# Chunk resets of the selective scan carried by delta, scan/product semaphores regrouped, more state products on VectorE, x1T evacuation moved to ScalarE

A Trainium2 kernel in raw Bass, reviewed for correctness before it was run.

## The reference

~~~python
import numpy as np
import jax
import jax.numpy as jnp
def _softmax(x, axis=-1):
    return jax.nn.softmax(x, axis=axis)
def _gelu(x):
    return jax.nn.gelu(x, approximate=True)
def _silu(x):
    return jax.nn.silu(x)
def _sigmoid(x):
    return jax.nn.sigmoid(x)
def _layernorm(x, axis=-1, eps=1e-05):
    m = jnp.mean(x, axis=axis, keepdims=True)
    v = jnp.var(x, axis=axis, keepdims=True)
    return (x - m) / jnp.sqrt(v + eps)
def _scatter_add(tgt, idx, src, axis=0):
    return tgt.at[idx].add(src)
def _segment_sum(src, seg, n):
    return jax.ops.segment_sum(src, seg, n)
kernel_name = 'mk_decoder_postln_d1_seqx_r4_25ef60'
def setup_inputs(seed: int=0):
    np.random.seed(seed)
    _w = jnp.asarray
    def _rec_inputs():
        import jax
        import jax.numpy as jnp
        _rk = jax.random.key(seed)
        x = -0.0002928 + 1 * jax.random.normal(jax.random.fold_in(_rk, 1), (32, 256, 256), jnp.float32)
        _lenS = 256 - jax.random.randint(jax.random.fold_in(_rk, 7), (32,), 0, max(1, 256 // 4) + 1, jnp.int32)
        _lenS2 = 256 - jax.random.randint(jax.random.fold_in(_rk, 8), (32,), 0, max(1, 256 // 4) + 1, jnp.int32)
        _ctx_1024P = jax.random.normal(jax.random.fold_in(_rk, 11), (32, 16, 256), jnp.float32)
        _ctx_1024c = jax.random.dirichlet(jax.random.fold_in(_rk, 511), 0.3 * jnp.ones((16,), jnp.float32), (32, 256))
        _ctx_1024t = jnp.einsum('bsk,bkd->bsd', _ctx_1024c, _ctx_1024P)
        _ctx_1024t = _ctx_1024t * jax.lax.rsqrt(jnp.mean(jnp.square(_ctx_1024t)) + 1e-12) * 0.953939
        ctx_1024 = -1.39393e-06 + 0.999914 * (_ctx_1024t + 0.3 * jax.random.normal(jax.random.fold_in(_rk, 611), (32, 256, 256), jnp.float32))
        return (x, ctx_1024)
    x, ctx_1024 = _rec_inputs()
    def _L0_attn_setup():
        import jax, jax.numpy as jnp
        import numpy as np
        CHUNK = 64
        key = jax.random.key(seed)
        ks = jax.random.split(key, 8)
        d_model, d_inner, n_state, dt_rank, k = (256, 512, 16, 64, 3)
        B, L = (2, 256)
        s = 0.02
        return {'x': jax.random.normal(ks[0], (B, L, d_model), jnp.float32), 'W_in': jax.random.normal(ks[1], (2 * d_inner, d_model), jnp.float32) * s, 'b_in': jnp.zeros((2 * d_inner,), jnp.float32), 'conv_w': jax.random.normal(ks[2], (d_inner, 1, k), jnp.float32) * s, 'conv_b': jnp.zeros((d_inner,), jnp.float32), 'W_x': jax.random.normal(ks[3], (dt_rank + 2 * n_state, d_inner), jnp.float32) * s, 'W_dt': jax.random.normal(ks[4], (d_inner, dt_rank), jnp.float32) * s, 'b_dt': jnp.zeros((d_inner,), jnp.float32), 'A_log': jax.random.normal(ks[5], (d_inner, n_state), jnp.float32), 'W_out': jax.random.normal(ks[6], (d_model, d_inner), jnp.float32) * s, 'b_out': jnp.zeros((d_model,), jnp.float32)}
    _L0_attn_all = _L0_attn_setup()
    _L0_attn_in = {k: v for k, v in _L0_attn_all.items() if k in ('W_in', 'b_in', 'conv_w', 'conv_b', 'W_x', 'W_dt', 'b_dt', 'A_log', 'W_out', 'b_out')}
    del _L0_attn_all
    def _L0_xattn_setup():
        import jax, jax.numpy as jnp
        import numpy as np
        D_MODEL = 256
        N_HEADS = 16
        D_K = D_MODEL // N_HEADS
        key = jax.random.key(seed)
        ks = jax.random.split(key, 11)
        B, S = (2, 512)
        scale = 1.0 / np.sqrt(D_MODEL)
        return {'query': jax.random.normal(ks[0], (B, S, D_MODEL), jnp.float32), 'key': jax.random.normal(ks[1], (B, S, D_MODEL), jnp.float32), 'value': jax.random.normal(ks[2], (B, S, D_MODEL), jnp.float32), 'w_q': jax.random.normal(ks[3], (D_MODEL, D_MODEL), jnp.float32) * scale, 'b_q': jnp.zeros((D_MODEL,), jnp.float32), 'w_k': jax.random.normal(ks[4], (D_MODEL, D_MODEL), jnp.float32) * scale, 'b_k': jnp.zeros((D_MODEL,), jnp.float32), 'w_v': jax.random.normal(ks[5], (D_MODEL, D_MODEL), jnp.float32) * scale, 'b_v': jnp.zeros((D_MODEL,), jnp.float32), 'w_o': jax.random.normal(ks[6], (D_MODEL, D_MODEL), jnp.float32) * scale, 'b_o': jnp.zeros((D_MODEL,), jnp.float32)}
    _L0_xattn_all = _L0_xattn_setup()
    _L0_xattn_in = {k: v for k, v in _L0_xattn_all.items() if k in ('w_q', 'b_q', 'w_k', 'b_k', 'w_v', 'b_v', 'w_o', 'b_o')}
    del _L0_xattn_all
    def _L0_ffn_setup():
        import jax, jax.numpy as jnp
        import numpy as np
        D_MODEL = 256
        D_FF = 704
        N_EXPERTS = 8
        key = jax.random.key(seed)
        k_in, k1, k2, k3 = jax.random.split(key, 4)
        scale = 0.02
        inputs = jax.random.normal(k_in, (4, N_EXPERTS * 512, D_MODEL), dtype=jnp.float32)
        w1 = jax.random.normal(k1, (N_EXPERTS, D_MODEL, D_FF), dtype=jnp.float32) * scale
        w3 = jax.random.normal(k3, (N_EXPERTS, D_MODEL, D_FF), dtype=jnp.float32) * scale
        w2 = jax.random.normal(k2, (N_EXPERTS, D_FF, D_MODEL), dtype=jnp.float32) * scale
        return {'inputs': inputs, 'w1': w1, 'w3': w3, 'w2': w2}
    _L0_ffn_all = _L0_ffn_setup()
    _L0_ffn_in = {k: v for k, v in _L0_ffn_all.items() if k in ('w1', 'w3', 'w2')}
    del _L0_ffn_all
    return {'x': x, 'ctx_1024': ctx_1024, 'L0_attn_W_in': _L0_attn_in['W_in'], 'L0_attn_b_in': _L0_attn_in['b_in'], 'L0_attn_conv_w': _L0_attn_in['conv_w'], 'L0_attn_conv_b': _L0_attn_in['conv_b'], 'L0_attn_W_x': _L0_attn_in['W_x'], 'L0_attn_W_dt': _L0_attn_in['W_dt'], 'L0_attn_b_dt': _L0_attn_in['b_dt'], 'L0_attn_A_log': _L0_attn_in['A_log'], 'L0_attn_W_out': _L0_attn_in['W_out'], 'L0_attn_b_out': _L0_attn_in['b_out'], 'L0_xattn_w_q': _L0_xattn_in['w_q'], 'L0_xattn_b_q': _L0_xattn_in['b_q'], 'L0_xattn_w_k': _L0_xattn_in['w_k'], 'L0_xattn_b_k': _L0_xattn_in['b_k'], 'L0_xattn_w_v': _L0_xattn_in['w_v'], 'L0_xattn_b_v': _L0_xattn_in['b_v'], 'L0_xattn_w_o': _L0_xattn_in['w_o'], 'L0_xattn_b_o': _L0_xattn_in['b_o'], 'L0_ffn_w1': _L0_ffn_in['w1'], 'L0_ffn_w3': _L0_ffn_in['w3'], 'L0_ffn_w2': _L0_ffn_in['w2']}
def reference(x, ctx_1024, L0_attn_W_in, L0_attn_b_in, L0_attn_conv_w, L0_attn_conv_b, L0_attn_W_x, L0_attn_W_dt, L0_attn_b_dt, L0_attn_A_log, L0_attn_W_out, L0_attn_b_out, L0_xattn_w_q, L0_xattn_b_q, L0_xattn_w_k, L0_xattn_b_k, L0_xattn_w_v, L0_xattn_b_v, L0_xattn_w_o, L0_xattn_b_o, L0_ffn_w1, L0_ffn_w3, L0_ffn_w2):
    import jax
    import jax.numpy as jnp
    def _L0_attn_ref(x, W_in, b_in, conv_w, conv_b, W_x, W_dt, b_dt, A_log, W_out, b_out):
        import jax, jax.numpy as jnp
        import numpy as np
        CHUNK = 64
        Bsz, L, _ = x.shape
        d_inner, n_state = A_log.shape
        dt_rank = W_dt.shape[1]
        k = conv_w.shape[-1]
        xr = x @ W_in.T + b_in
        xc, res = jnp.split(xr, 2, axis=-1)
        h = jnp.transpose(xc, (0, 2, 1))
        h = jax.lax.conv_general_dilated(h, conv_w, window_strides=(1,), padding=[(k - 1, 0)], dimension_numbers=('NCH', 'OIH', 'NCH'), feature_group_count=d_inner)
        h = h + conv_b[None, :, None]
        u = jax.nn.silu(jnp.transpose(h, (0, 2, 1)))
        xp = u @ W_x.T
        dlt, Bm, Cm = jnp.split(xp, [dt_rank, dt_rank + n_state], axis=-1)
        delta = jax.nn.softplus(dlt @ W_dt.T + b_dt)
        A = -jnp.exp(A_log)
        dA = jnp.exp(jnp.einsum('bld,dn->bldn', delta, A))
        dBu = jnp.einsum('bld,bln,bld->bldn', delta, Bm, u)
        nc = L // CHUNK
        dA_c = dA.reshape(Bsz, nc, CHUNK, d_inner, n_state).transpose(2, 0, 1, 3, 4)
        dBu_c = dBu.reshape(Bsz, nc, CHUNK, d_inner, n_state).transpose(2, 0, 1, 3, 4)
        C_c = Cm.reshape(Bsz, nc, CHUNK, n_state).transpose(2, 0, 1, 3)
        def step(carry, inp):
            a, bu, c = inp
            carry = a * carry + bu
            y = jnp.einsum('bkdn,bkn->bkd', carry, c)
            return (carry, y)
        init = jnp.zeros((Bsz, nc, d_inner, n_state), x.dtype)
        _, ys = jax.lax.scan(step, init, (dA_c, dBu_c, C_c))
        y = ys.transpose(1, 2, 0, 3).reshape(Bsz, L, d_inner)
        y = y * jax.nn.silu(res)
        return y @ W_out.T + b_out
    def _L0_xattn_ref(query, key, value, w_q, b_q, w_k, b_k, w_v, b_v, w_o, b_o):
        import jax, jax.numpy as jnp
        import numpy as np
        D_MODEL = 256
        N_HEADS = 16
        D_K = D_MODEL // N_HEADS
        B, S, _ = query.shape
        def proj(x, w, b):
            y = jnp.einsum('bsd,ed->bse', x, w) + b
            return y.reshape(B, -1, N_HEADS, D_K).transpose(0, 2, 1, 3)
        q = proj(query, w_q, b_q)
        k = proj(key, w_k, b_k)
        v = proj(value, w_v, b_v)
        scores = jnp.einsum('bhqd,bhkd->bhqk', q, k) / np.sqrt(D_K)
        attn = jax.nn.softmax(scores, axis=-1)
        out = jnp.einsum('bhqk,bhkd->bhqd', attn, v)
        out = out.transpose(0, 2, 1, 3).reshape(B, S, D_MODEL)
        out = jnp.einsum('bsd,ed->bse', out, w_o) + b_o
        return out
    def _L0_ffn_ref(inputs, w1, w3, w2):
        import jax, jax.numpy as jnp
        import numpy as np
        D_MODEL = 256
        D_FF = 704
        N_EXPERTS = 8
        B, T, D = inputs.shape
        E = w1.shape[0]
        C = T // E
        x = inputs.reshape(B, E, C, D)
        gate = jnp.einsum('becd,edf->becf', x, w1)
        up = jnp.einsum('becd,edf->becf', x, w3)
        h = jax.nn.silu(gate) * up
        out = jnp.einsum('becf,efd->becd', h, w2)
        return out.reshape(B, T, D)
    x = _layernorm(x + _L0_attn_ref(x, L0_attn_W_in, L0_attn_b_in, L0_attn_conv_w, L0_attn_conv_b, L0_attn_W_x, L0_attn_W_dt, L0_attn_b_dt, L0_attn_A_log, L0_attn_W_out, L0_attn_b_out), axis=-1)
    x = _layernorm(x + _L0_xattn_ref(x, ctx_1024, ctx_1024, L0_xattn_w_q, L0_xattn_b_q, L0_xattn_w_k, L0_xattn_b_k, L0_xattn_w_v, L0_xattn_b_v, L0_xattn_w_o, L0_xattn_b_o), axis=-1)
    x = _layernorm(x + _L0_ffn_ref(x, L0_ffn_w1, L0_ffn_w3, L0_ffn_w2), axis=-1)
    return x
_drawn_inputs = setup_inputs
def setup_inputs(seed=0):
    import zlib
    import numpy as np
    out = dict(_drawn_inputs(seed))
    spreads = {'L0_attn_b_in': (0.0, 0.8),
     'L0_attn_conv_b': (0.0, 0.8),
     'L0_attn_b_dt': (0.0, 0.8),
     'L0_attn_b_out': (0.0, 0.1),
     'L0_xattn_b_q': (0.0, 0.405),
     'L0_xattn_b_k': (0.0, 0.8),
     'L0_xattn_b_v': (0.0, 0.1),
     'L0_xattn_b_o': (0.0, 0.1)}
    factors = {'L0_attn_W_in': 8.0,
     'L0_attn_conv_w': 8.0,
     'L0_attn_W_x': 8.0,
     'L0_attn_W_dt': 8.0,
     'L0_attn_A_log': 8.0,
     'L0_attn_W_out': 8.0}
    for name, (base, spread) in spreads.items():
        noise = np.random.default_rng([zlib.crc32(name.encode()), seed]).standard_normal(out[name].shape)
        drawn = base * np.exp(spread * noise) if base else spread * noise
        out[name] = jnp.asarray(drawn.astype(out[name].dtype))
    for name, factor in factors.items():
        out[name] = (out[name] * factor).astype(out[name].dtype)
    return out
~~~

## The kernel before

This version passed the check below.

Parts that the change does not touch are left out, as marked.

~~~python
import math
from contextlib import ExitStack
import numpy as np
import concourse.bass as bass
from concourse import mybir
F32 = mybir.dt.float32
F32R = mybir.dt.float32r
ALU = mybir.AluOpType
ACT = mybir.ActivationFunctionType
AX = mybir.AxisListType
P = 128
B, L, D = 32, 256, 256
DI, NS, RANK, TAPS = 512, 16, 64, 3
CH = 64
NCH = L // CH
ND = DI // P
KD = D // P
TT = L // P
H, DK = 16, 16
HG = 4
NG = H // HG
SK = 96
E, FF = 8, 704
FT = (FF + P - 1) // P
FL = FF - (FT - 1) * P
FU = FF + 2 * FL
EC = L // E
ET = B * EC
EJ = ET // P
ND_PS = 4
EPS = 1e-5
CT = 32
NU = DI // CT
QS = 4
NDA = 3
NB = 3
NH = 7
RP = 4
HC_DVE = [(1, 0), (1, 1), (4, 1), (5, 0), (5, 1), (6, 1), (8, 0), (9, 1), (10, 0), (10, 1), (14, 1)]
HC_POOL = [t for t in range(NU) if (t, 0) not in HC_DVE or (t, 1) not in HC_DVE]
NPROB = 5
NX = 4
BC = 2 * P
ARENA = (NH + NB + 4 + RP) * QS * L
EXP_LN = "natural_log_exp_and_others"
SLOTS = 16
O_CONV = 1
O_GATE = 2
O_SILU = 9
O_XP = 9
O_DT = 10
O_SP = 10
O_REP = 13
O_SCAN = 17
O_OUT = 36
O_N1 = 40
O_K = 31
O_X1T = 40
O_Q = 43
O_V = 44
O_LD = 48
O_S = 48
O_MT = 52
O_E = 57
O_PV = 61
O_ON = 63
O_ONT = 78
O_OF = 80
O_N2 = 82
O_X2T = 94
LATE_S = (B - 2) * H + 2
LATE_ST = (B - 2) * H - 6
# ... lines 73 to 106 left out
class Shared:
    def __init__(self, nc, ctx, io, x2_dram, x2T_dram):
        self.io, self.x2_dram, self.x2T_dram = io, x2_dram, x2T_dram
        self.ident = ctx.enter_context(nc.sbuf_tensor("ident", [P, P], F32))
        self.arena = ctx.enter_context(nc.sbuf_tensor("arena", [P, ARENA], F32))
# ... lines 112 to 115 left out
        self.x, self.xT, self.w13_in, self.w2_in = ([ctx.enter_context(nc.semaphore(f"{n}_loaded_{i}")) for i in range(2)]
                                           for n in ("x2", "x2T", "w13", "w2"))
        self.x2_st = [ctx.enter_context(nc.semaphore(f"x2_stored_{i}")) for i in range(2)]
        self.x2T_st = ctx.enter_context(nc.semaphore("x2T_stored"))
        self.last = ctx.enter_context(nc.semaphore("last_columns_ready"))
# ... lines 121 to 144 left out
def mixers(nc, io, x2_dram, scratch, shared):
    q_dram, k_dram, m_dram, d_dram, w_dram, bc_dram = scratch
    with ExitStack() as ctx:
        def sb(name, shape, dt=F32):
            return ctx.enter_context(nc.sbuf_tensor(name, shape, dt))
        def sem(name):
            return ctx.enter_context(nc.semaphore(name))
# ... lines 152 to 188 left out
        m_rows = sb("m_rows", [HG * TT, 2, 2, P], F32R)
        probs = sb("probs", [P, NPROB, TT, L])
        oT = sb("oT", [P, 2, L])
        rsum = sb("rsum", [P, TT, HG])
        on = sb("on", [P, TT, D])
        onT = x1T
        x2T = sb("x2T_batch", [P, KD, L])
        def bank(name, shape):
            return ctx.enter_context(nc.psum_tensor(name, shape, F32))
        dA = [bank(f"dA_ps{i}", [P, 2, NCH, CH]) for i in range(NDA)]
        y_ps = bank("y_ps", [P, L + P])
        a_ps = bank("a_ps", [P, 2, L])
        f_ps = bank("f_ps", [P, 2, L])
        s_ps = bank("s_ps", [P, TT, L])
        st_ps = bank("st_ps", [P, TT, L])
        def scores_bank(n):
            spare = dA[0][:].rearrange("p q c t -> p q (c t)")
            return spare if n >= LATE_S and n % 2 else s_ps[:]
        def scores_T_bank(n):
            spare = dA[1][:].rearrange("p q c t -> p q (c t)")
            return spare if n >= LATE_ST and n % 2 else st_ps[:]
        s_conv_ld, s_bias_ld = sem("conv_weights_loaded"), sem("bias_loaded")
        s_const = sem("weights_loaded")
        s_front = sem("front_weights_loaded")
        s_const_p = sem("const_set_pool")
        s_const_v = sem("const_set_dve")
        s_const_a = sem("const_set_act")
        s_xT, s_ctxT, s_xtok = sem("xT_loaded"), sem("ctxT_loaded"), sem("x_tok_loaded")
        s_conv_mm, s_conv = sem("conv_done"), sem("conv_evacuated")
        s_gate_mm, s_gate = sem("gate_done"), sem("gate_evacuated")
        s_gsilu, s_u = sem("gate_silu_done"), sem("u_ready")
        s_xp_mm, s_xp = sem("x_proj_done"), sem("x_proj_evacuated")
        s_bc_st = sem("bc_in_dram")
        s_bc = [sem(f"bc_replicated_{i}") for i in range(2)]
        s_dt_mm, s_delta, s_w = sem("dt_proj_done"), sem("delta_ready"), sem("w_ready")
        s_d_st, s_w_st = sem("delta_in_dram"), sem("w_in_dram")
        s_rep = [sem(f"delta_w_replicated_{i}") for i in range(NU // 4)]
        s_dA, s_dBu = sem("dA_ready"), sem("dBu_ready")
        s_scan, s_scan_v = [sem(f"half_{i}_scanned") for i in range(2)], sem("scan_done_in_psum")
        s_hC, s_hC_v = sem("hC_done_pool"), sem("hC_done_dve")
        s_sum = sem("states_summed")
        s_g = sem("gated")
        s_out_mm = sem("out_proj_done")
        s_r1, s_st1, s_mv1, s_ln1 = sem("residual1"), sem("stats1"), sem("moments1"), sem("ln1_steps")
        s_x1 = sem("x1_ready")
        s_x1T_mm, s_x1T = sem("x1T_transposed"), sem("x1T_ready")
        s_q_mm, s_q_hi, s_q_lo = sem("q_done"), sem("q_high"), sem("q_low")
        s_k_mm, s_k_hi, s_k_lo = sem("k_done"), sem("k_high"), sem("k_low")
# ... lines 237 to 252 left out
        odd = h[:, 3, 0, 0:1]
        rows, row_scales = (h[:, i].rearrange("p q t -> p (q t)")[:, 0:BC + 2 * L] for i in (1, 2))
        bias_parts = [(odd, "odd"), (rows, "rows"), (row_scales, "row_scales"), (a_neg[:], "a_log")]
        front_weights = [(w_x[:], "w_x"), (w_dt[:], "w_dt"), (w_gate[:], "w_gate")]
        weights = [
            (sel[:], "sel"), (w_out[:], "w_out"),
            (w_k[:], "w_k"), (ident[:], "ident"), (w_q[:], "w_q"), (w_v[:], "w_v"), (w_o[:], "w_o"),
        ]
        N_WEIGHTS = len(weights)
        N_ROWS = 3 + NDA
        N_CONV = 5 + NDA + TAPS * KD
        N_SET = N_CONV + 2
        STACK_DMAS = 9
        X2_DMAS = P // EC
        block = ctx.enter_context(nc.Block())
        @block.sync
        def _(sp):
            for tile, name in bias_parts:
                sp.dma_start(tile, io[name]).then_inc(s_bias_ld, 16)
            sp.dma_start(w_xc.rearrange("p q t -> p (q t)"), io["w_xc"]).then_inc(s_conv_ld, 16)
            sp.dma_start(conv_rows, io["conv_rows"].partition_broadcast(P)).then_inc(s_conv_ld, 16)
            def load_weights():
                for tile, name in front_weights:
                    sp.dma_start(tile, io[name]).then_inc(s_front, 16)
                sp.wait_ge(s_const_v, N_SET)
                for tile, name in weights:
                    sp.dma_start(tile, io[name]).then_inc(s_const, 16)
                sp.wait_ge(s_const_p, 4)
            def load_x(b):
                src = of_batch(io["xT"], b)
                wait_all(sp, (s_conv_mm, ND, b.back(1), ND), (s_gate_mm, ND, b.back(1), ND))
                sp.dma_start(xT[:, :, TAPS - 1:], src).then_inc(s_xT, 16)
                if not b.back(1):
                    load_weights()
            def bc_load(b):
                wait_all(sp, (s_bc_st, 16, b, 16), (s_hC, len(HC_POOL), b.back(2), len(HC_POOL)),
                         (s_hC_v, len(HC_DVE), b.back(2), len(HC_DVE)))
                rows = bc_dram[b.par].rearrange("(j a q) t -> j (a q t)", j=4, a=2)
                for j in range(4):
                    dst = bc_r[CT * j:CT * (j + 1), b.par].rearrange("p a q t -> p (a q t)")
                    sp.dma_start(dst, rows[j].partition_broadcast(CT)).then_inc(s_bc[b.par], 16)
            def delta_store(b):
                wait_all(sp, (s_delta, 2, b, 2), *[(s, 128, b.back(2), 128) for s in s_rep])
                sp.dma_start(d_dram[b.par], delta[:].rearrange("p k t -> p (k t)")).then_inc(s_d_st, 16)
            def w_store(b):
                wait_all(sp, (s_w, 1, b, 1), *[(s, 128, b.back(2), 128) for s in s_rep])
                sp.dma_start(w_dram[b.par], u[:].rearrange("p k t -> p (k t)")).then_inc(s_w_st, 16)
            def replicate(part):
                def piece(b):
                    n = b.value(NU // RP, part)
                    cols = slice(RP * L * part, RP * L * (part + 1))
                    wait_all(sp, (s_d_st, 16, b, 16), (s_w_st, 16, b, 16))
                    if n >= 2:
                        sp.wait_ge(s_dA, 2 * RP * (n - 1))
                        sp.wait_ge(s_dBu, RP * (n - 1))
                    for tile, dram in ((delta_r, d_dram), (w_r, w_dram)):
                        src = dram[b.par].rearrange("(i s) c -> i (s c)", s=4)[:, cols]
                        for j in range(4):
                            dst = tile[CT * j:CT * (j + 1), n % 2].rearrange("p g t -> p (g t)")
                            sp.dma_start(dst, src).then_inc(s_rep[part], 16)
                return piece
            def load_x_tok(b):
# ... lines 315 to 386 left out
            sp.wait_ge(s_m_dram, 16 * B * NG)
            sp.wait_ge(s_d_st, 16 * B)
            sp.wait_ge(s_w_st, 16 * B)
            sp.wait_ge(s_bc_st, 16 * B)
        @block.gpsimd
        def _(pool):
            nc.gpsimd.memset(k_st[4 * DK:SK].bitcast(F32), 0.0).then_inc(s_const_p, 1)
            pool.wait_ge(s_const_p, 1)
            nc.gpsimd.memset(q_st[4 * DK:SK].bitcast(F32), 0.0).then_inc(s_const_p, 1)
            pool.wait_ge(s_const_p, 2)
            nc.gpsimd.memset(v[:], 1.0).then_inc(s_const_p, 1)
            pool.wait_ge(s_const_p, 3)
            nc.gpsimd.memset(k_st[4 * DK:4 * DK + 2].bitcast(F32), 1.0).then_inc(s_const_p, 1)
            pool.wait_ge(s_const_v, N_SET)
            def w_piece(b):
                pool.wait_ge(s_delta, b.value(2, 2))
                pool.wait_ge(s_xp_mm, b.value(1, 1))
                pool.tensor_tensor(u[:], u[:], delta[:], ALU.mult).then_inc(s_w, 1)
            def dBu_piece(t):
                def piece(b):
                    n = b.value(NU, t)
                    pool.wait_ge(s_rep[t // 4], b.value(128, 128))
                    pool.wait_ge(s_bc[b.par], b.same_parity(64))
                    if n >= NB:
                        pool.wait_ge(s_scan[1], n - NB + 1)
                    pool.tensor_tensor(dBu[:, n % NB], w_r[:, n // RP % 2, t % RP].unsqueeze(1).to_broadcast([P, QS, L]),
                                       bc_r[:, b.par, 0], ALU.mult).then_inc(s_dBu, 1)
                return piece
            def hC_piece(t):
                def piece(b):
                    n = b.value(NU, t)
                    halves = [half for half in range(2) if (t, half) not in HC_DVE]
                    states = slice(2 * halves[0], 2 * halves[-1] + 2)
                    pool.wait_ge(s_scan[halves[-1]], n + 1)
                    pool.tensor_tensor(h[:, n % NH, states], h[:, n % NH, states], bc_r[:, b.par, 1, states],
                                       ALU.mult).then_inc(s_hC, 1)
                return piece
            run_steps([
# ... lines 425 to 429 left out
        def _(act):
            nc.scalar.preload_act_table_set(EXP_LN)
            act.wait_ge(s_bias_ld, 16 * len(bias_parts))
            act.wait_ge(s_const_v, N_ROWS)
            nc.scalar.activation(bias[:], rows, ACT.Copy).then_inc(s_const_a, 1)
            nc.scalar.activation(a_neg[:], a_neg[:], ACT.Exp).then_inc(s_const_a, 1)
            def conv_evac(half):
                def piece(b):
                    act.wait_ge(s_conv_mm, b.value(ND, 2 * half + 2))
                    if b.back(1):
                        act.wait_ge(s_w_st, b.back(1).value(16, 16))
                    nc.scalar.activation(u[:, 2 * half:2 * half + 2], a_ps[:], ACT.Copy).then_inc(s_conv, 1)
                return piece
            def gate_evac(half):
                def piece(b):
                    act.wait_ge(s_gate_mm, b.value(ND, 2 * half + 2))
                    if b.back(2):
                        act.wait_ge(s_g, b.back(2).value(ND, 2 * half + 2))
                    nc.scalar.activation(gate[:, b.par, 2 * half:2 * half + 2], f_ps[:], ACT.Copy).then_inc(s_gate, 1)
                return piece
            def silu_gate(b):
# ... lines 451 to 469 left out
            def xp_evac(b):
                act.wait_ge(s_xp_mm, b.value(1, 1))
                if b.back(1):
                    act.wait_ge(s_dt_mm, b.back(1).value(ND, ND))
                    act.wait_ge(s_bc_st, b.back(1).value(16, 16))
                nc.scalar.activation(xp[0:RANK + 2 * NS], a_ps[0:RANK + 2 * NS, 0, :], ACT.Copy).then_inc(s_xp, 1)
            def softplus(b):
                if not b.back(1):
                    act.wait_ge(s_const_v, N_SET)
                    act.wait_ge(s_const_p, 4)
                if b.back(1):
                    act.wait_ge(s_w, b.back(1).value(1, 1))
                    act.wait_ge(s_d_st, b.back(1).value(16, 16))
                for half, ps in enumerate((a_ps, f_ps)):
                    act.wait_ge(s_dt_mm, b.value(ND, 2 * half + 2))
                    nc.scalar.activation(delta[:, 2 * half:2 * half + 2], ps[:], ACT.Softplus).then_inc(s_delta, 1)
                nc.scalar.preload_act_table_set(EXP_LN)
            def decay(t, half):
                def piece(b):
                    n = b.value(2 * NU, 2 * t + half)
                    act.wait_ge(s_rep[t // 4], b.value(128, 128))
                    if n >= NDA:
                        act.wait_ge(s_scan[(n - NDA) % 2], (n - NDA) // 2 + 1)
                    for q in range(2):
                        last = nc.scalar.activation(
                            dA[n % NDA][:, q, :, 1:],
                            delta_r[:, n // (2 * RP) % 2, t % RP].rearrange("p (c t) -> p c t", t=CH)[:, :, 1:],
                            ACT.Exp, scale=a_neg[:, t, 2 * half + q:2 * half + q + 1])
                    last.then_inc(s_dA, 1)
                return piece
            def norm(i, s_mv, s_steps, s_x):
                def piece(b):
                    act.wait_ge(s_mv, b.value(TT, TT))
                    nc.scalar.activation(rstd[:, i], mv[:, i, :, 1], ACT.Ln, bias=eps).then_inc(s_steps, 1)
                    act.wait_ge(s_steps, b.value(5, 1))
                    nc.scalar.activation(rstd[:, i], rstd[:, i], ACT.Exp, scale=-0.5).then_inc(s_steps, 1)
                    act.wait_ge(s_steps, b.value(5, 2))
                    nc.scalar.activation(nrstd[:, i], rstd[:, i], ACT.Copy, scale=-1.0).then_inc(s_steps, 1)
                    act.wait_ge(s_steps, b.value(5, 3))
                    for tt in range(TT):
                        nc.scalar.activation(shift[:, i, tt:tt + 1], mv[:, i, tt, 0:1], ACT.Identity,
                                             scale=nrstd[:, i, tt:tt + 1]).then_inc(s_steps, 1)
                    for tt in range(TT):
                        act.wait_ge(s_steps, b.value(5, 4 + tt))
                        nc.scalar.activation(xt[:, b.c % NX, tt], xt[:, b.c % NX, tt], ACT.Identity, bias=shift[:, i, tt:tt + 1],
                                             scale=rstd[:, i, tt:tt + 1]).then_inc(s_x, 1)
                return piece
            def v_evac(b):
# ... lines 518 to 520 left out
                nc.scalar.activation(v[:, b.par, :, :, 0:DK], f_ps[:].rearrange("p a (h i) -> p a h i", i=DK),
                                     ACT.Copy).then_inc(s_v, 1)
            def high(s_mm, s_hi, s_dram, steps_back):
                def piece(b):
                    act.wait_ge(s_mm, b.value(KD, KD))
                    if b.back(steps_back):
                        act.wait_ge(s_dram, b.back(steps_back).value(16, 16))
                    nc.scalar.activation(parts[:, 0], a_ps[:], ACT.Copy).then_inc(s_hi, 1)
                return piece
            def bc_store(b):
                wait_all(act, (s_xp, 1, b, 1), (s_bc[b.par], 32, b.back(2), 64 - 32 * b.par))
                act.dma_start(bc_dram[b.par], xp[RANK:RANK + 2 * NS]).then_inc(s_bc_st, 16)
            def store_x2(b):
                rows = x2_dram.rearrange("(a e n r) d -> n e r a d", a=TT, e=P // EC, r=EC)
                rows = rows[bass.ds(b.c, 1)].rearrange("n e r a d -> (n e) r a d")
                wait_all(act, (s_x2, TT, b, TT))
                for q in range(X2_DMAS):
                    act.dma_start(rows[q], xt[EC * q:EC * (q + 1), b.c % NX]).then_inc(s_x2_st[b.par], 16)
            def softmax_exp(hd):
                def piece(b):
# ... lines 541 to 544 left out
                    nc.scalar.activation(probs[:, n % NPROB], scores_T_bank(n), ACT.Exp,
                                         scale=float(DK) ** -0.5).then_inc(s_exp, 1)
                return piece
            def oT_evac(gr):
                def piece(b):
                    act.wait_ge(s_pv, b.value(NG, gr + 1))
                    before = b if gr >= 2 else b.back(1)
                    if before:
                        act.wait_ge(s_on_mm, before.value(NG, gr - 1 if gr >= 2 else NG + gr - 1))
                    nc.scalar.activation(oT[:, gr % 2], f_ps[:, 0], ACT.Copy).then_inc(s_oT, 1)
                return piece
            def onT_evac(b):
                act.wait_ge(s_onT_mm, b.value(1, 1))
                act.wait_ge(s_q_mm, b.ahead(2).value(KD, KD))
                nc.scalar.activation(onT[:], a_ps[:], ACT.Copy).then_inc(s_onT, 1)
            def x2T_evac(b):
                act.wait_ge(s_x2T_mm, b.value(1, 1))
                if b.back(1):
                    act.wait_ge(s_x2T_st, b.back(1).value(16, 16))
                if b.c == B - 1:
                    for e in range(2):
                        nc.scalar.activation(shared.x2T[:, e, :, ET - EC:], a_ps[:, :, EC * e:EC * (e + 1)],
                                             ACT.Copy).then_inc(shared.last, 1)
                nc.scalar.activation(x2T[:], a_ps[:], ACT.Copy).then_inc(s_x2T, 1)
            def max_high(gr):
                def piece(b):
# ... lines 571 to 576 left out
                    nc.scalar.activation(m_rows[:, gr % 2, 0], y_ps[0:HG * TT, L:], ACT.Copy,
                                         scale=-1.0).then_inc(s_m_hi, 1)
                return piece
            def max_store(gr):
# ... lines 581 to 594 left out
            run_steps([
# ... lines 596 to 606 left out
                *[(O_MT + HG * gr + 1, max_high(gr)) for gr in range(NG)],
                (O_N2, norm(1, s_mv2, s_ln2, s_x2)),
                *[(O_CONV + 4 * half + 3, conv_evac(half)) for half in range(2)],
                (O_ONT - 1, onT_evac),
                *[(O_PV + HG * gr + 1, oT_evac(gr)) for gr in range(NG)],
                (O_XP + 1, bc_store),
                (O_Q + 1, high(s_q_mm, s_q_hi, s_k_dram, 0)),
                *[(O_SCAN + t - 1, decay(t, 1)) for t in range(NU)],
                *[(O_E + hd, softmax_exp(hd)) for hd in range(H)],
                (O_X2T, x2T_evac),
                (O_N1 - 3, norm(0, s_mv1, s_ln1, s_x1)),
            ], B)
        @block.vector
        def _(dve):
            nc.vector.memset(xT[:, :, 0:TAPS - 1], 0.0).then_inc(s_const_v, 1)
            nc.vector.memset(eps, EPS).then_inc(s_const_v, 1)
            for i in range(NDA):
                nc.vector.memset(dA[i][:], 0.0).then_inc(s_const_v, 1)
            dve.wait_ge(s_bias_ld, 16 * len(bias_parts))
            nc.vector.tensor_tensor(rows, rows, row_scales, ALU.mult).then_inc(s_const_v, 1)
            dve.wait_ge(s_conv_ld, 32)
            for tap in range(TAPS):
                for k in range(KD):
                    nc.vector.tensor_tensor(w_conv[:, tap, k], w_xc[:, 2 * k:2 * k + 2].rearrange("p q t -> p (q t)"),
                                            conv_rows[:, tap * DI:(tap + 1) * DI], ALU.mult).then_inc(s_const_v, 1)
            dve.wait_ge(s_const_a, 1)
            for first, last, cols in ((0, 96, BC), (96, P, 2 * BC)):
                nc.vector.scalar_tensor_tensor(out=bias[first:last, 0:cols], in0=bias[first:last, 0:cols].bitcast(F32),
                                               scalar=odd[first:last], in1=rows[first:last, 0:cols],
                                               op0=ALU.mult, op1=ALU.add).then_inc(s_const_v, 1)
            nc.vector.memset(xp[RANK + 2 * NS:RANK + 2 * NS + 1], 1.0).then_inc(s_const_v, 1)
            dve.wait_ge(s_const_a, 2)
            nc.vector.tensor_scalar(a_neg[:], a_neg[:], -1.0, None, ALU.mult).then_inc(s_const_v, 1)
            dve.wait_ge(s_const_v, N_SET)
            dve.wait_ge(s_const_p, 4)
            dve.wait_ge(s_const, 16 * N_WEIGHTS)
            def scan(t, half):
                def piece(b):
                    n = b.value(NU, t)
                    dve.wait_ge(s_dA, 2 * n + half + 1)
                    dve.wait_ge(s_dBu, n + 1)
                    decays = dA[(2 * n + half) % NDA][:].rearrange("p q c t -> p (q c t)")
                    dst = h[:, n % NH, 2 * half:2 * half + 2].rearrange("p q t -> p (q t)")
                    if (t, half) not in HC_DVE:
                        if n >= NH:
                            dve.wait_ge(s_sum, (n - NH) // 4 + 1)
                    else:
                        dst = decays
                    nc.vector.tensor_tensor_scan(
                        dst, decays, dBu[:, n % NB, 2 * half:2 * half + 2].rearrange("p q t -> p (q t)"),
                        0.0, ALU.mult, ALU.add).then_inc(s_scan_v if (t, half) in HC_DVE else s_scan[half], 1)
                return piece
            def hC_piece(t, half):
                def piece(b):
                    n = b.value(NU, t)
                    state = dA[(2 * n + half) % NDA]
                    dve.wait_ge(s_scan_v, b.value(len(HC_DVE), HC_DVE.index((t, half)) + 1))
                    if n >= NH:
                        dve.wait_ge(s_sum, (n - NH) // 4 + 1)
                    nc.vector.tensor_tensor(
                        h[:, n % NH, 2 * half:2 * half + 2], state[:].rearrange("p q c t -> p q (c t)"),
                        bc_r[:, b.par, 1, 2 * half:2 * half + 2], ALU.mult).then_inc(s_hC_v, 1)
                return piece
            def clear_starts(t, half):
                def piece(b):
                    state = dA[(2 * b.value(NU, t) + half) % NDA]
                    dve.wait_ge(s_hC_v, b.value(len(HC_DVE), HC_DVE.index((t, half)) + 1))
                    nc.vector.memset(state[:, :, :, 0:1], 0.0).then_inc(s_scan[half], 1)
                return piece
            def gating(m):
                def piece(b):
                    dve.wait_ge(s_sum, b.value(ND, m + 1))
                    dve.wait_ge(s_gsilu, b.value(1, 1))
                    if b.back(1):
                        dve.wait_ge(s_out_mm, b.back(1).value(TT, TT))
                    nc.vector.tensor_tensor(g[:, m], y_ps[:, 0:L], gate[:, b.par, m], ALU.mult).then_inc(s_g, 1)
                return piece
            def residual(i, s_mm, src_ps, s_r, s_st, s_mv, s_steps, s_in, per_batch):
                def piece(b):
                    r = xt[:, b.c % NX]
                    dve.wait_ge(s_mm, b.value(TT, TT))
                    dve.wait_ge(s_in, b.value(per_batch, per_batch))
                    nc.vector.tensor_tensor(r, src_ps[:], r, ALU.add).then_inc(s_r, 1)
                    dve.wait_ge(s_r, b.value(1, 1))
                    for tt in range(TT):
# ... lines 692 to 719 left out
            def head_norm(gr):
                def piece(b):
# ... lines 722 to 728 left out
                    nc.vector.reciprocal(rsum[:], src[:, :, :, DK]).then_inc(s_rsum, 1)
                    dve.wait_ge(s_rsum, b.value(NG, gr + 1))
                    if b.back(1):
                        dve.wait_ge(s_onT_mm, b.back(1).value(1, 1))
                    dst = on[:, :, HG * DK * gr:HG * DK * (gr + 1)].rearrange("p a (h i) -> p a h i", i=DK)
                    nc.vector.tensor_tensor(dst, src[:, :, :, 0:DK],
                                            rsum[:].unsqueeze(3).to_broadcast([P, TT, HG, DK]),
                                            ALU.mult).then_inc(s_on, 1)
                return piece
            def x1T_evac(b):
                dve.wait_ge(s_x1T_mm, b.value(1, 1))
                if b.back(3):
                    dve.wait_ge(s_of_mm, b.back(3).value(TT, TT))
                nc.vector.tensor_copy(x1T[:], a_ps[:]).then_inc(s_x1T, 1)
            run_steps([
                *[(O_SCAN + t, scan(t, 0)) for t in range(NU)],
                (O_OF + 1, residual(1, s_of_mm, a_ps, s_r2, s_st2, s_mv2, s_ln2, s_x1, TT)),
                (O_X1T + 1, x1T_evac),
                (O_K + 1, low(s_k_hi, s_k_lo)),
                (O_OUT + 1, residual(0, s_out_mm, a_ps, s_r1, s_st1, s_mv1, s_ln1, s_xtok, 16)),
                *[(O_ON + HG * gr + 1, head_norm(gr)) for gr in range(NG)],
                *[(O_SCAN + t, scan(t, 1)) for t in range(NU)],
                *[(O_SCAN + t, hC_piece(t, half)) for t, half in HC_DVE],
                *[(O_S + hd + 1, row_max(hd)) for hd in range(H)],
                *[(O_SCAN + 4 * m + 6, gating(m)) for m in range(ND)],
                *[(O_SCAN + t, clear_starts(t, half)) for t, half in HC_DVE],
                (O_Q + 1, low(s_q_hi, s_q_lo)),
                *[(O_MT + HG * gr + 1, max_low(gr)) for gr in range(NG)],
            ], B)
        @block.tensor
        def _(pe):
            pe.wait_ge(s_const_v, N_CONV)
            bank_a, bank_f, bank_y = Bank(), Bank(), Bank()
            def mm(out, lhsT, rhs, first, last):
                return nc.tensor.matmul(out, lhsT, rhs, start=first, stop=last)
# ... lines 764 to 797 left out
            def x_proj(b):
                if not b.back(1):
                    pe.wait_ge(s_front, 16 * len(front_weights))
                    pe.wait_ge(s_const_v, N_SET)
                pe.wait_ge(s_u, b.value(1, 1))
                bank_a.wait_read(pe)
# ... lines 804 to 807 left out
            def dt_proj(m):
                def piece(b):
                    bank, ps = ((bank_a, a_ps), (bank_f, f_ps))[m // 2]
                    pe.wait_ge(s_xp, b.value(1, 1))
                    if m % 2 == 0:
                        bank.wait_read(pe)
                    mm(ps[:, m % 2], w_dt[:, m * P:(m + 1) * P], xp[:], True, True).then_inc(s_dt_mm, 1)
                    bank.read_by(s_delta, 2, b, m // 2 + 1)
                return piece
            def state_sum(m):
                def piece(b):
                    n = b.value(NU, 4 * m)
                    if m == 0 and not b.back(1):
                        pe.wait_ge(s_const, 16 * N_WEIGHTS)
                        pe.wait_ge(s_const_p, 4)
                    pe.wait_ge(s_hC, b.value(len(HC_POOL), sum(t < 4 * m + 4 for t in HC_POOL)))
                    pe.wait_ge(s_hC_v, b.value(len(HC_DVE), sum(t < 4 * m + 4 for t, _ in HC_DVE)))
                    bank_y.wait_read(pe)
                    for q in range(QS):
# ... lines 827 to 869 left out
            def x_of(b):
                return xt[:, b.c % NX]
            def transpose(source, s_src, per, s_mm, s_read, bank, dst):
                def piece(b):
                    src = source(b)
                    pe.wait_ge(s_src, b.value(per, per))
                    bank.wait_read(pe)
                    for k in range(KD):
                        for tt in range(TT):
# ... lines 879 to 883 left out
            def q_proj(m):
                def piece(b):
                    pe.wait_ge(s_x1T, b.value(1, 1))
                    if m == 0:
                        bank_a.wait_read(pe)
# ... lines 889 to 893 left out
                    bank_a.read_by(s_q_lo, 1, b, 1)
                return piece
            def scores(hd):
                def piece(b):
                    pe.wait_ge(s_stack[hd // HG], b.value(STACK_DMAS * 16, STACK_DMAS * 16))
                    n = b.value(H, hd)
                    if n:
                        pe.wait_ge(s_max, n - 1 if n > LATE_S + 1 else n)
                    if n == LATE_S + 1:
                        for half in range(2):
                            pe.wait_ge(s_scan[half], NU * B)
                    out = scores_bank(n)
                    for tt in range(TT):
                        i = mm(out[:, tt], q_st[:, hd, tt * P:(tt + 1) * P], k_st[:, hd], True, True)
                    i.then_inc(s_s_mm, 1)
                return piece
            def max_transpose(gr):
                def piece(b):
                    pe.wait_ge(s_max, b.value(H, HG * gr + HG))
# ... lines 913 to 916 left out
                    bank_y.read_by(s_m_lo, NG, b, gr + 1)
                return piece
            def scores_T(hd):
                def piece(b):
                    pe.wait_ge(s_m_row, b.value(NG * 16, 16 * (hd // HG) + 16))
                    n = b.value(H, hd)
                    if n:
                        pe.wait_ge(s_exp, n - 1 if n > LATE_ST + 1 else n)
                    if n == LATE_ST + 1:
                        for half in range(2):
                            pe.wait_ge(s_scan[half], NU * B)
                    out = scores_T_bank(n)
                    for kt in range(TT):
                        i = mm(out[:, kt], k_st[:, hd, kt * P:(kt + 1) * P], q_st[:, hd], True, True)
                    i.then_inc(s_st_mm, 1)
                return piece
            def pv(gr):
                def piece(b):
                    pe.wait_ge(s_exp, b.value(H, HG * gr + HG))
# ... lines 936 to 955 left out
            def attn_out(tt):
                def piece(b):
# ... lines 958 to 962 left out
                    for k in range(KD):
                        i = mm(a_ps[:, tt, :], onT[:, k, tt * P:(tt + 1) * P], w_o[:, k], False,
                               tt == TT - 1 and k == KD - 1)
                    i.then_inc(s_of_mm, 1)
                    bank_a.read_by(s_r2, 1, b, 1)
                return piece
# ... lines 969 to 989 left out
def experts(nc, out, shared):
    with ExitStack() as ctx:
        def sb(name, shape, dt=F32):
            return ctx.enter_context(nc.sbuf_tensor(name, shape, dt))
        def sem(name):
            return ctx.enter_context(nc.semaphore(name))
        HALF = ET // 2
# ... lines 997 to 1003 left out
        def bank(name):
            return ctx.enter_context(nc.psum_tensor(name, [P, HALF], F32))
# ... lines 1006 to 1014 left out
        OUTS = P // EC
# ... lines 1016 to 1048 left out
        def _(act):
# ... lines 1050 to 1061 left out
            def norm(b):
# ... lines 1063 to 1065 left out
                nc.scalar.preload_act_table_set(EXP_LN)
                nc.scalar.activation(rstd[:], tmp[:, 4], ACT.Ln, bias=eps[:, 0:1], scale=1.0 / D).then_inc(f_act, 1)
                act.wait_ge(f_act, b.value(2, 1))
                nc.scalar.activation(rstd[:], rstd[:], ACT.Exp, scale=-0.5).then_inc(f_act, 1)
            run_steps([(2 * SLOTS, norm), (SLOTS + 1, gates)], E)
        @block.vector
        def _(dve):
            nc.vector.memset(eps[:], EPS).then_inc(f_const_v, 1)
            def product(i):
                def piece(b):
# ... lines 1076 to 1083 left out
                    nc.vector.tensor_tensor(hT[first:last, i // 2, HALF * (i % 2):HALF * (i % 2 + 1)],
                                            silu[first:last, i % 2], ups[first:last], ALU.mult).then_inc(f_h, 1)
                return piece
            def shifts(b):
# ... lines 1088 to 1176 left out
def decoder_layer(nc, io, out):
    x2_dram = nc.dram_tensor("x2_rows", (E * ET, D), F32, kind="Internal").ap()
    x2T_dram = nc.dram_tensor("x2_columns", (KD, E, P, ET), F32, kind="Internal").ap()
    q_dram = nc.dram_tensor("q_parts_dram", (2, 2, D, L), F32, kind="Internal").ap()
    k_dram = nc.dram_tensor("k_parts_dram", (2, 2, D, L), F32, kind="Internal").ap()
    m_dram = nc.dram_tensor("max_rows_dram", (NG, 2, HG * L), F32, kind="Internal").ap()
    d_dram = nc.dram_tensor("delta_dram", (2, P, ND * L), F32, kind="Internal").ap()
    w_dram = nc.dram_tensor("w_dram", (2, P, ND * L), F32, kind="Internal").ap()
    bc_dram = nc.dram_tensor("bc_dram", (2, 2 * NS, L), F32, kind="Internal").ap()
# ... lines 1186 to 1189 left out
def layouts(inputs):
# ... lines 1191 to 1220 left out
    return {
# ... lines 1222 to 1237 left out
        "sel": np.tile(np.eye(CT, dtype=np.float32), (P // CT, 1)),
    }
def kernel(**inputs):
# ... lines 1241 to 1244 left out
    io = {k.removeprefix("in_"): nc.dram_tensor(k, a.shape, mybir.dt.from_np(a.dtype), kind="ExternalInput").ap()
          for k, a in arrays.items()}
    out = nc.dram_tensor("out", (B, L, D), F32, kind="ExternalOutput").ap()
# ... lines 1248 to 1251 left out
~~~

## The change

The scan must restart from zero every `CH` columns. Instead of keeping zeroed columns in the PSUM decay tiles and clearing them again after each in-place scan, the code sets the chunk-start columns of `delta` to `CUT` once `w = u * delta` is formed, so `exp(a * CUT)` gives an exact zero decay. This removes the `clear_starts` memsets and lets ScalarE write whole rows of `dA`. The VectorE time saved goes to two more state products, and the evacuation of `x1T` moves to ScalarE.

~~~diff
--- before.py
+++ after.py
@@ -28,16 +28,17 @@
 ET = B * EC
 EJ = ET // P
 ND_PS = 4
 EPS = 1e-5
+CUT = 1e20
 CT = 32
 NU = DI // CT
 QS = 4
 NDA = 3
 NB = 3
 NH = 7
 RP = 4
-HC_DVE = [(1, 0), (1, 1), (4, 1), (5, 0), (5, 1), (6, 1), (8, 0), (9, 1), (10, 0), (10, 1), (14, 1)]
+HC_DVE = [(1, 0), (1, 1), (3, 1), (4, 1), (5, 0), (5, 1), (6, 1), (8, 0), (9, 1), (10, 0), (10, 1), (12, 1), (14, 1)]
 HC_POOL = [t for t in range(NU) if (t, 0) not in HC_DVE or (t, 1) not in HC_DVE]
 NPROB = 5
 NX = 4
 BC = 2 * P
@@ -194,19 +195,19 @@
         onT = x1T
         x2T = sb("x2T_batch", [P, KD, L])
         def bank(name, shape):
             return ctx.enter_context(nc.psum_tensor(name, shape, F32))
-        dA = [bank(f"dA_ps{i}", [P, 2, NCH, CH]) for i in range(NDA)]
+        dA = [bank(f"dA_ps{i}", [P, 2, L]) for i in range(NDA)]
         y_ps = bank("y_ps", [P, L + P])
         a_ps = bank("a_ps", [P, 2, L])
         f_ps = bank("f_ps", [P, 2, L])
         s_ps = bank("s_ps", [P, TT, L])
         st_ps = bank("st_ps", [P, TT, L])
         def scores_bank(n):
-            spare = dA[0][:].rearrange("p q c t -> p q (c t)")
+            spare = dA[0][:]
             return spare if n >= LATE_S and n % 2 else s_ps[:]
         def scores_T_bank(n):
-            spare = dA[1][:].rearrange("p q c t -> p q (c t)")
+            spare = dA[1][:]
             return spare if n >= LATE_ST and n % 2 else st_ps[:]
         s_conv_ld, s_bias_ld = sem("conv_weights_loaded"), sem("bias_loaded")
         s_const = sem("weights_loaded")
         s_front = sem("front_weights_loaded")
@@ -220,12 +221,12 @@
         s_xp_mm, s_xp = sem("x_proj_done"), sem("x_proj_evacuated")
         s_bc_st = sem("bc_in_dram")
         s_bc = [sem(f"bc_replicated_{i}") for i in range(2)]
         s_dt_mm, s_delta, s_w = sem("dt_proj_done"), sem("delta_ready"), sem("w_ready")
-        s_d_st, s_w_st = sem("delta_in_dram"), sem("w_in_dram")
+        s_cut, s_d_st, s_w_st = sem("delta_cut_at_chunks"), sem("delta_in_dram"), sem("w_in_dram")
         s_rep = [sem(f"delta_w_replicated_{i}") for i in range(NU // 4)]
         s_dA, s_dBu = sem("dA_ready"), sem("dBu_ready")
-        s_scan, s_scan_v = [sem(f"half_{i}_scanned") for i in range(2)], sem("scan_done_in_psum")
+        s_scan = [sem(f"half_{i}_scanned") for i in range(2)]
         s_hC, s_hC_v = sem("hC_done_pool"), sem("hC_done_dve")
         s_sum = sem("states_summed")
         s_g = sem("gated")
         s_out_mm = sem("out_proj_done")
@@ -258,10 +259,10 @@
             (sel[:], "sel"), (w_out[:], "w_out"),
             (w_k[:], "w_k"), (ident[:], "ident"), (w_q[:], "w_q"), (w_v[:], "w_v"), (w_o[:], "w_o"),
         ]
         N_WEIGHTS = len(weights)
-        N_ROWS = 3 + NDA
-        N_CONV = 5 + NDA + TAPS * KD
+        N_ROWS = 3
+        N_CONV = 5 + TAPS * KD
         N_SET = N_CONV + 2
         STACK_DMAS = 9
         X2_DMAS = P // EC
         block = ctx.enter_context(nc.Block())
@@ -291,9 +292,9 @@
                 for j in range(4):
                     dst = bc_r[CT * j:CT * (j + 1), b.par].rearrange("p a q t -> p (a q t)")
                     sp.dma_start(dst, rows[j].partition_broadcast(CT)).then_inc(s_bc[b.par], 16)
             def delta_store(b):
-                wait_all(sp, (s_delta, 2, b, 2), *[(s, 128, b.back(2), 128) for s in s_rep])
+                wait_all(sp, (s_cut, 1, b, 1), *[(s, 128, b.back(2), 128) for s in s_rep])
                 sp.dma_start(d_dram[b.par], delta[:].rearrange("p k t -> p (k t)")).then_inc(s_d_st, 16)
             def w_store(b):
                 wait_all(sp, (s_w, 1, b, 1), *[(s, 128, b.back(2), 128) for s in s_rep])
                 sp.dma_start(w_dram[b.par], u[:].rearrange("p k t -> p (k t)")).then_inc(s_w_st, 16)
@@ -401,8 +402,11 @@
             def w_piece(b):
                 pool.wait_ge(s_delta, b.value(2, 2))
                 pool.wait_ge(s_xp_mm, b.value(1, 1))
                 pool.tensor_tensor(u[:], u[:], delta[:], ALU.mult).then_inc(s_w, 1)
+                pool.wait_ge(s_w, b.value(1, 1))
+                starts = delta[:].rearrange("p k (c t) -> p k c t", t=CH)[:, :, :, 0:1]
+                nc.gpsimd.memset(starts, CUT).then_inc(s_cut, 1)
             def dBu_piece(t):
                 def piece(b):
                     n = b.value(NU, t)
                     pool.wait_ge(s_rep[t // 4], b.value(128, 128))
@@ -488,14 +492,17 @@
                 def piece(b):
                     n = b.value(2 * NU, 2 * t + half)
                     act.wait_ge(s_rep[t // 4], b.value(128, 128))
                     if n >= NDA:
-                        act.wait_ge(s_scan[(n - NDA) % 2], (n - NDA) // 2 + 1)
+                        b_was, rest = divmod(n - NDA, 2 * NU)
+                        was = divmod(rest, 2)
+                        if was in HC_DVE:
+                            act.wait_ge(s_hC_v, len(HC_DVE) * b_was + HC_DVE.index(was) + 1)
+                        else:
+                            act.wait_ge(s_scan[was[1]], NU * b_was + was[0] + 1)
                     for q in range(2):
                         last = nc.scalar.activation(
-                            dA[n % NDA][:, q, :, 1:],
-                            delta_r[:, n // (2 * RP) % 2, t % RP].rearrange("p (c t) -> p c t", t=CH)[:, :, 1:],
-                            ACT.Exp, scale=a_neg[:, t, 2 * half + q:2 * half + q + 1])
+                            dA[n % NDA][:, q], delta_r[:, n // (2 * RP) % 2, t % RP], ACT.Exp, scale=a_neg[:, t, 2 * half + q:2 * half + q + 1])
                     last.then_inc(s_dA, 1)
                 return piece
             def norm(i, s_mv, s_steps, s_x):
                 def piece(b):
@@ -526,8 +533,13 @@
                     if b.back(steps_back):
                         act.wait_ge(s_dram, b.back(steps_back).value(16, 16))
                     nc.scalar.activation(parts[:, 0], a_ps[:], ACT.Copy).then_inc(s_hi, 1)
                 return piece
+            def x1T_evac(b):
+                act.wait_ge(s_x1T_mm, b.value(1, 1))
+                if b.back(3):
+                    act.wait_ge(s_of_mm, b.back(3).value(TT, TT))
+                nc.scalar.activation(x1T[:], a_ps[:], ACT.Copy).then_inc(s_x1T, 1)
             def bc_store(b):
                 wait_all(act, (s_xp, 1, b, 1), (s_bc[b.par], 32, b.back(2), 64 - 32 * b.par))
                 act.dma_start(bc_dram[b.par], xp[RANK:RANK + 2 * NS]).then_inc(s_bc_st, 16)
             def store_x2(b):
@@ -612,17 +624,16 @@
                 (O_XP + 1, bc_store),
                 (O_Q + 1, high(s_q_mm, s_q_hi, s_k_dram, 0)),
                 *[(O_SCAN + t - 1, decay(t, 1)) for t in range(NU)],
                 *[(O_E + hd, softmax_exp(hd)) for hd in range(H)],
+                (O_X1T, x1T_evac),
                 (O_X2T, x2T_evac),
                 (O_N1 - 3, norm(0, s_mv1, s_ln1, s_x1)),
             ], B)
         @block.vector
         def _(dve):
             nc.vector.memset(xT[:, :, 0:TAPS - 1], 0.0).then_inc(s_const_v, 1)
             nc.vector.memset(eps, EPS).then_inc(s_const_v, 1)
-            for i in range(NDA):
-                nc.vector.memset(dA[i][:], 0.0).then_inc(s_const_v, 1)
             dve.wait_ge(s_bias_ld, 16 * len(bias_parts))
             nc.vector.tensor_tensor(rows, rows, row_scales, ALU.mult).then_inc(s_const_v, 1)
             dve.wait_ge(s_conv_ld, 32)
             for tap in range(TAPS):
@@ -644,35 +655,29 @@
                 def piece(b):
                     n = b.value(NU, t)
                     dve.wait_ge(s_dA, 2 * n + half + 1)
                     dve.wait_ge(s_dBu, n + 1)
-                    decays = dA[(2 * n + half) % NDA][:].rearrange("p q c t -> p (q c t)")
+                    decays = dA[(2 * n + half) % NDA][:].rearrange("p q t -> p (q t)")
                     dst = h[:, n % NH, 2 * half:2 * half + 2].rearrange("p q t -> p (q t)")
                     if (t, half) not in HC_DVE:
                         if n >= NH:
                             dve.wait_ge(s_sum, (n - NH) // 4 + 1)
                     else:
                         dst = decays
                     nc.vector.tensor_tensor_scan(
                         dst, decays, dBu[:, n % NB, 2 * half:2 * half + 2].rearrange("p q t -> p (q t)"),
-                        0.0, ALU.mult, ALU.add).then_inc(s_scan_v if (t, half) in HC_DVE else s_scan[half], 1)
+                        0.0, ALU.mult, ALU.add).then_inc(s_scan[half], 1)
                 return piece
             def hC_piece(t, half):
                 def piece(b):
                     n = b.value(NU, t)
                     state = dA[(2 * n + half) % NDA]
-                    dve.wait_ge(s_scan_v, b.value(len(HC_DVE), HC_DVE.index((t, half)) + 1))
+                    dve.wait_ge(s_scan[half], n + 1)
                     if n >= NH:
                         dve.wait_ge(s_sum, (n - NH) // 4 + 1)
                     nc.vector.tensor_tensor(
-                        h[:, n % NH, 2 * half:2 * half + 2], state[:].rearrange("p q c t -> p q (c t)"),
+                        h[:, n % NH, 2 * half:2 * half + 2], state[:],
                         bc_r[:, b.par, 1, 2 * half:2 * half + 2], ALU.mult).then_inc(s_hC_v, 1)
-                return piece
-            def clear_starts(t, half):
-                def piece(b):
-                    state = dA[(2 * b.value(NU, t) + half) % NDA]
-                    dve.wait_ge(s_hC_v, b.value(len(HC_DVE), HC_DVE.index((t, half)) + 1))
-                    nc.vector.memset(state[:, :, :, 0:1], 0.0).then_inc(s_scan[half], 1)
                 return piece
             def gating(m):
                 def piece(b):
                     dve.wait_ge(s_sum, b.value(ND, m + 1))
@@ -734,25 +739,18 @@
                     nc.vector.tensor_tensor(dst, src[:, :, :, 0:DK],
                                             rsum[:].unsqueeze(3).to_broadcast([P, TT, HG, DK]),
                                             ALU.mult).then_inc(s_on, 1)
                 return piece
-            def x1T_evac(b):
-                dve.wait_ge(s_x1T_mm, b.value(1, 1))
-                if b.back(3):
-                    dve.wait_ge(s_of_mm, b.back(3).value(TT, TT))
-                nc.vector.tensor_copy(x1T[:], a_ps[:]).then_inc(s_x1T, 1)
             run_steps([
                 *[(O_SCAN + t, scan(t, 0)) for t in range(NU)],
                 (O_OF + 1, residual(1, s_of_mm, a_ps, s_r2, s_st2, s_mv2, s_ln2, s_x1, TT)),
-                (O_X1T + 1, x1T_evac),
                 (O_K + 1, low(s_k_hi, s_k_lo)),
                 (O_OUT + 1, residual(0, s_out_mm, a_ps, s_r1, s_st1, s_mv1, s_ln1, s_xtok, 16)),
                 *[(O_ON + HG * gr + 1, head_norm(gr)) for gr in range(NG)],
                 *[(O_SCAN + t, scan(t, 1)) for t in range(NU)],
                 *[(O_SCAN + t, hC_piece(t, half)) for t, half in HC_DVE],
                 *[(O_S + hd + 1, row_max(hd)) for hd in range(H)],
                 *[(O_SCAN + 4 * m + 6, gating(m)) for m in range(ND)],
-                *[(O_SCAN + t, clear_starts(t, half)) for t, half in HC_DVE],
                 (O_Q + 1, low(s_q_hi, s_q_lo)),
                 *[(O_MT + HG * gr + 1, max_low(gr)) for gr in range(NG)],
             ], B)
         @block.tensor
@@ -899,8 +897,9 @@
                     n = b.value(H, hd)
                     if n:
                         pe.wait_ge(s_max, n - 1 if n > LATE_S + 1 else n)
                     if n == LATE_S + 1:
+                        pe.wait_ge(s_hC_v, len(HC_DVE) * B)
                         for half in range(2):
                             pe.wait_ge(s_scan[half], NU * B)
                     out = scores_bank(n)
                     for tt in range(TT):
@@ -922,8 +921,9 @@
                     n = b.value(H, hd)
                     if n:
                         pe.wait_ge(s_exp, n - 1 if n > LATE_ST + 1 else n)
                     if n == LATE_ST + 1:
+                        pe.wait_ge(s_hC_v, len(HC_DVE) * B)
                         for half in range(2):
                             pe.wait_ge(s_scan[half], NU * B)
                     out = scores_T_bank(n)
                     for kt in range(TT):
~~~

## The check

The check is the build for the chip, then a run in the instruction-level simulator with its race detector on. The run must end, and the outputs must be finite and agree with the reference within bounds. The ways it can end:

A. it passes
B. a data race: two accesses to the same memory (SBUF, PSUM or DRAM) that nothing orders, a PSUM bank conflict among them
C. a semaphore race: a wait that different increments can meet, or an increment or clear that is not ordered with a wait and can change what the wait sees
D. deadlock or hang: instructions wait on each other for ever, whether the build finds the cycle, the simulator stops, or the run times out
E. NaN or inf turns up in an output or on the way
F. wrong values: finite, but they differ from the reference by more than the check allows
G. a read of memory that was never written or still holds another tile's data, or an access out of bounds
H. the build refuses the kernel: no space, an operand or instruction that the hardware rules do not allow, or a check of the builder such as low-precision accumulation
I. the chip stops the program with an error

## The review, before the run

**Numerics of `CUT`.** `a_neg` is `-exp(A_log)`, and `A_log` is a normal draw times 8 over 8192 entries, so roughly ±31.
- The magnitude of `a_neg` therefore lies between about 3e-14 and 3e13.
- Times 1e20 this is 3e6 to 3e33. It stays below the fp32 maximum, and its negative exponential is exactly 0.
- The skill's ScalarE page describes scale and bias as one fp32 fused step before the lookup, with −Inf mapping to 0, so no NaN source appears.
- A decay of 0 times a finite state plus `dBu` equals the old reset. Column 0 of `q = 1` is also a chunk start, so flattening `q t` stays right.

**`delta`.** Softplus writes it, and Pool reads it for `w`. Pool then does `pool.wait_ge(s_w, b.value(1, 1))` before the memset, so even Pool's own cores are ordered.
- `delta_store` waits `(s_cut, 1, b, 1)`, which transitively covers `s_delta`.
- The next softplus waits `s_d_st`, which follows the cut.
- `w` keeps the true delta, and `delta_r` feeds only `decay` in the code shown.

**`dA` banks.** The shape `[P, 2, L]` is 2 KiB, one bank. ScalarE now writes all 512 columns, so dropping the initial memset leaves nothing unwritten.
- For reuse, `decay` n waits on n−3. A VectorE product there means `s_hC_v >= 13*b_was + index + 1`; otherwise `s_scan[half] >= 16*b_was + t + 1`.
- `HC_DVE` is sorted by (t, half). Its pieces run at `O_SCAN + t`, 17 to 32, with a batch pitch of 16, so batches do not interleave and the index matches the issue order.
- `decay(t, 1)` waits on (t−1, 0). That product sits behind `scan(t-1, 1)`, which of ScalarE's decays needs none later than the earlier `decay(t-1, 1)`, so these waits between ScalarE and VectorE make no cycle.

**Weaker meaning of `s_scan`.** It no longer covers the product that reads PSUM.
- `dBu_piece` needs only the scans, and Pool's `hC_piece` only its own halves.
- The two late users of `dA[0]` and `dA[1]` gained `pe.wait_ge(s_hC_v, len(HC_DVE) * B)`. The last product, (14, 1), precedes the last scan in VectorE's queue, so this adds no stall cycle.
- `hC_piece` waits `s_scan[half] >= n + 1`, correct because every scan now increments it once.

**New pairs (3, 1) and (12, 1).** Pool then handles half 0 of units 3 and 12. `HC_POOL` stays at 13 units, since only 1, 5 and 10 are fully on VectorE. `state_sum` and `bc_load` compute their counts from the lists. `h` slots still wait on `s_sum`.

**Constant counts.** VectorE now issues 2 memsets, 1 row product (3 = `N_ROWS`), 6 `w_conv` products and 2 bias operations (11 = `N_CONV`), then 2 more (13 = `N_SET`). These match.

**`x1T_evac` on ScalarE.** The body is the same, with the same `s_x1T_mm` and `s_of_mm` waits and the same `s_x1T` increment. `onT_evac` already writes this tile with a ScalarE Copy, so the dtype is accepted.
- `q_proj(b-1)` finishes before the overwrite, through `s_of_mm(b-3)` or, in the first batches, through `bank_a` and `s_q_lo`.
- In ScalarE's queue it sits at step 40, after `norm(0)` at 37 and after the `conv_evac(1)` of batch b+2 at the same step (32 + 8), which frees `a_ps`.
- `x_proj` of b+2 falls at 41, after the transpose if that is at `O_X1T`.
- VectorE loses an implicit wait on the transpose, but `residual(1)` still reaches it through `s_of_mm`.

**Least trusted place.** The step lists of SyncE, Pool and TensorE are partly hidden. `delta_store` now blocks SyncE until Pool reaches `w_piece`, and ScalarE now blocks on the x1T transpose. `w_store` already waited for the same Pool piece, and replications fall at 13 + 4·part if spaced by four, away from steps 11 and 12. Only an odd hidden ordering would close a loop.

A 0.81, B 0.05, C 0.02, D 0.06, E 0.01, F 0.02, G 0.01, H 0.02, I 0.00

Forecast: A.

## The result

The version passed the check. It also gave the right result on a Trainium2 chip.

## An earlier try

An earlier version of this change produced NaN or inf:

~~~text
NonfiniteError: dt.float32@arena_set+14336:[[18432, 128], [1, 256]]_scaled_and_biased has 4 nonfinite elements, 0.01220703125%
~~~

From that version to this one:

~~~diff
--- before.py
+++ after.py
@@ -23,19 +23,19 @@
 E, FF = 8, 704
 FT = (FF + P - 1) // P
 FL = FF - (FT - 1) * P
 FU = FF + 2 * FL
 EC = L // E
 ET = B * EC
 EJ = ET // P
 ND_PS = 4
 EPS = 1e-5
-CUT = 1e30
+CUT = 1e20
 CT = 32
 NU = DI // CT
 QS = 4
 NDA = 3
 NB = 3
 NH = 7
 RP = 4
 HC_DVE = [(1, 0), (1, 1), (3, 1), (4, 1), (5, 0), (5, 1), (6, 1), (8, 0), (9, 1), (10, 0), (10, 1), (12, 1), (14, 1)]
 HC_POOL = [t for t in range(NU) if (t, 0) not in HC_DVE or (t, 1) not in HC_DVE]
~~~

## Why

**The numbers, which an earlier try decides.** The reset rests on `exp(a * CUT)` being exactly 0 while `a * CUT` stays finite. `A_log` is a normal draw times 8. Over 8192 entries it reaches about ±31, so the magnitude of `a` runs from about 3e-14 to 3e13.

With `CUT = 1e20` the product lies between about 3e6 and 3e33 in magnitude. That is below the fp32 maximum of 3.4e38, and its negative exponential is 0.

With `CUT = 1e30` the limit on `a` is 3.4e8. This means `A_log` above about 19.6, only 2.46 standard deviations out. The earlier try stopped there, with 4 nonfinite elements in `_scaled_and_biased`. The 0.01220703125% is 4 out of 128 × 256. Four is also `NCH`, the number of chunk starts in one row of `L` columns, so one partition overflowing fits the count. The stop was in the affine step, before the exponential. The diff shown from that try to this one is the constant alone.

A cut far too small would fail in another way: the decay at the start would not be 0, and state would leak between chunks as finite wrong values (not run).

**`delta` while it is cut.** Pool forms `w` first, waits `pool.wait_ge(s_w, b.value(1, 1))`, then sets the starts and increments `s_cut`. The store waits `(s_cut, 1, b, 1)`. The next softplus waits `s_d_st`, which comes after the cut. Had the store kept `s_delta`, nothing would order the DMA read with the memset. Had the memset come before the product, `w` would carry 1e20 (neither run).

**`dA` banks.** Formerly `clear_starts` raised `s_scan` after the product, so one wait covered both readers. Now every scan raises `s_scan` itself. `decay` therefore picks `s_hC_v` for pairs in `HC_DVE` and `s_scan` for the rest. For example, (1, 0) is tile 2 of a batch and its bank returns at tile 5, (2, 1). A wait on `s_scan` there would let ScalarE overwrite the bank while VectorE still reads it (not run).

`HC_DVE.index(was) + 1` is right because the list is sorted in issue order and a batch's scan steps, 17 to 32, fill one pitch of 16. The late score tiles that borrow `dA[0]` and `dA[1]` gained the wait for all 13 × 32 = 416 products, at their first odd tiles, 483 and 475.

**Constant counts.** VectorE raises `s_const_v` to 3, then 11, then 13, which equals `N_ROWS`, `N_CONV` and `N_SET`. Leaving `NDA` in the sums would ask for 14 and 16 out of 13, and the waits would never end (not run).

**Unwritten memory.** The memsets of `dA` could go because `decay` now writes all 512 columns of the bank.

**`x1T_evac` on ScalarE.** It has the same waits and the same increment, and another ScalarE Copy already writes this tile. Its place among equal steps depends on `run_steps`, which is left out. The pass shows that the order does not hang.

**Not settled.** No run shows the margin of 1e20 for other draws. By the numbers, overflow needs `A_log` near 42.7, more than 5 standard deviations out. No run isolates any one of the new waits.

## On a chip

This version also gave the right result on a Trainium2 chip, so that question is closed for the inputs run there. One right run does not prove every ordering under other timings; for those the argument rests on the waits in the code. What the chip would have given with the overflowing constant is not run, though the skill's page "ScalarE: Activation LUTs" reports a measured exponential of 0 for −Inf.

## The review in hindsight

The forecast was right. The deciding step was the range: "Times 1e20 this is 3e6 to 3e33. It stays below the fp32 maximum". The same arithmetic with 1e30 gives up to 3e43 and finds the earlier failure.

There is one real flaw. The review added that −Inf maps to 0, "so no NaN source appears", as a second line of safety. The earlier try shows it would not have been one: the check refuses the nonfinite value after scale and bias, before the exponential is taken. Only the range argument carries the point.

The work on `decay` was also to the point. It noticed that `s_scan` no longer covers the product that reads PSUM, then followed every waiter on it in the code shown, the two late borrowers of `dA` included. The remaining doubt about a loop among the hidden step lists was marked as such, and the run closed it.

## What to carry to other kernels

When a huge constant stands in for infinity, multiply it by the largest and the smallest factor that the inputs can draw. The product must stay finite at one end and still saturate at the other. A function that handles infinity well does not help if the check looks at the value before the function. When an increment moves from the last reader of a buffer to an earlier instruction, go through every wait on that semaphore and ask which of them relied on the later reader.
